# A change to a kernel

A Trainium2 kernel in raw Bass. Each change is traced through the code before it is run; then its result is given, and at the end why.

## The inputs

The reference program's inputs, by name, type and shape:

~~~text
x: float32 [8, 256, 128]
ctx_1024: float32 [8, 64, 128]
mask_SxS2_if1: int32 [256, 64]
mask_BxS2_bk0: bool [8, 64]
L0_xattn_w_sim: float32 [384]
L0_xattn_b_sim: float32 [1]
L0_xattn_W_qv: float32 [512, 128]
L0_xattn_b_qv: float32 [128]
L0_ffn_gate_w: float32 [128, 8]
L0_ffn_gate_b: float32 [8]
L0_ffn_w1: float32 [8, 128, 512]
L0_ffn_b1: float32 [8, 512]
L0_ffn_w2: float32 [8, 512, 128]
L0_ffn_b2: float32 [8, 128]
L1_xattn_Wq: float32 [128, 128]
L1_xattn_bq: float32 [128]
L1_xattn_Wk: float32 [128, 128]
L1_xattn_bk: float32 [128]
L1_xattn_Wv: float32 [128, 128]
L1_xattn_bv: float32 [128]
L1_xattn_Wo: float32 [128, 128]
L1_xattn_bo: float32 [128]
L1_ffn_bn_gamma: float32 [128]
L1_ffn_bn_beta: float32 [128]
L1_ffn_w_q: float32 [2048, 128]
L1_ffn_keys_p: float32 [8, 32, 2, 128]
L1_ffn_down: float32 [8192, 128]
L1_ffn_up: float32 [8192, 128]
L2_xattn_q_w: float32 [128, 128]
L2_xattn_q_b: float32 [128]
L2_xattn_kv_w: float32 [128, 256]
L2_xattn_kv_b: float32 [256]
L2_xattn_proj_w: float32 [128, 128]
L2_xattn_proj_b: float32 [128]
L2_ffn_router_w0: float32 [128, 32]
L2_ffn_wg0: float32 [32, 128, 64]
L2_ffn_wu0: float32 [32, 128, 64]
L2_ffn_wd0: float32 [32, 64, 128]
L2_ffn_router_w1: float32 [128, 32]
L2_ffn_wg1: float32 [32, 128, 64]
L2_ffn_wu1: float32 [32, 128, 64]
L2_ffn_wd1: float32 [32, 64, 128]
L3_xattn_Wq: float32 [128, 1024]
L3_xattn_bq: float32 [1024]
L3_xattn_Wk: float32 [128, 1024]
L3_xattn_bk: float32 [1024]
L3_xattn_Wv: float32 [128, 1024]
L3_xattn_bv: float32 [1024]
L3_xattn_Wo: float32 [1024, 128]
L3_xattn_bo: float32 [128]
L3_xattn_ln_gamma: float32 [128]
L3_xattn_ln_beta: float32 [128]
L3_ffn_gate_w: float32 [64, 128]
L3_ffn_gate_bias: float32 [64]
L3_ffn_We_gate: float32 [64, 128, 64]
L3_ffn_We_up: float32 [64, 128, 64]
L3_ffn_We_down: float32 [64, 64, 128]
L3_ffn_Ws_gate: float32 [128, 64]
L3_ffn_Ws_up: float32 [128, 64]
L3_ffn_Ws_down: float32 [64, 128]
~~~

## The kernel

This version passes the check below. Parts that the changes do not touch are left out, as marked.

~~~python
from contextlib import ExitStack
import concourse.bass as bass
from concourse import mybir
F32 = mybir.dt.float32
F32R = mybir.dt.float32r
BF16 = mybir.dt.bfloat16
I32 = mybir.dt.int32
U32 = mybir.dt.uint32
U8 = mybir.dt.uint8
ALU = mybir.AluOpType
ACT = mybir.ActivationFunctionType
AX = mybir.AxisListType
P = 128
D = 128
B, S, C = 8, 256, 64
T = B * S
NT = T // P
BLK = 512
NB = T // BLK
TPB = BLK // P
H = 16
HC = H * C
# ... lines 23 to 40 left out
    def settle(self, ins):
        self.mark(ins)
        self.wait()
# ... lines 44 to 58 left out
COLS = {}
ROWS = {}
def _place(table, names):
    at = 0
# ... lines 63 to 70 left out
class Core:
# ... lines 72 to 79 left out
        self.XN = sb("XN", [P, NT, D])
        self.XT = sb("XT", [P, T])
        self.RA = sb("RA", [P, 12288])
        self.RB = sb("RB", [P, 16384])
        self.RC = sb("RC", [P, 8448])
        self.RW = sb("RW", [P, 4096])
        self.identf = sb("identf", [P, P])
# ... lines 87 to 92 left out
        self.before = sb("before", [P, G3 * G3])
        self.gates = sb("gates", [P, 2 * E2 + E3])
        self.eps = sb("eps", [P, 1])
        self.cols = sb("cols", [P, NCOLS])
        self.rows = sb("rows", [P, NROWS])
        self.ctxT = sb("ctxT", [P, B * C])
# ... lines 99 to 101 left out
        self.PS = ctx.enter_context(nc.psum_tensor("PS", [P, 8, BLK], F32))
        self.PB = self.PS[:].bitcast(BF16)
    def rounded(self, name, region, at, width, partitions=P):
# ... lines 105 to 114 left out
    def col(self, name, k=0):
        at, _ = COLS[name]
        return self.cols[:, at + k:at + k + 1]
    def row(self, name):
        at, width = ROWS[name]
        return self.rows[:, at:at + width]
def over(ap, axis, n):
    ap = ap.unsqueeze(axis)
    shape = list(ap.shape)
    shape[axis] = n
    return ap.broadcast_to(shape)
# ... lines 126 to 133 left out
        self.xt_ready = k.sem(f"{name}_xt_ready")
# ... lines 135 to 139 left out
def norm_vector(dve, k, nm, own, loaded=None, between=None):
    st, mom = k.stats, k.mom
    mean2, dif, m2, difsq, var, mean, std, rstd = (mom[:, j, :] for j in range(8))
    if not nm.counted:
        for t in range(NT):
            if loaded and t % TPB == 0:
                dve.wait_ge(loaded[t // TPB], 16)
            own.mark(dve.bn_stats(st[:, t, :], nm.src[:, t, :]))
        own.wait()
    own.mark(dve.tensor_tensor(mean2, st[:, :, 1], st[:, :, 4], ALU.add))
    own.mark(dve.tensor_tensor(dif, st[:, :, 1], st[:, :, 4], ALU.subtract))
    own.settle(dve.tensor_tensor(m2, st[:, :, 2], st[:, :, 5], ALU.add))
    own.mark(dve.tensor_scalar(mean, mean2, 0.5, None, ALU.mult))
    own.settle(dve.scalar_tensor_tensor(difsq, dif, D / 4.0, dif, ALU.mult, ALU.mult))
    dve.tensor_tensor(var, difsq, m2, ALU.add).then_inc(nm.var_ready, 1)
    if between:
        between()
    dve.wait_ge(nm.std_ready, 1)
    own.settle(dve.reciprocal(rstd, std))
    for t in range(NT):
        dve.tensor_scalar(k.XN[:, t, :], nm.src[:, t, :], mean[:, t:t + 1], rstd[:, t:t + 1],
                          ALU.subtract, ALU.mult).then_inc(nm.xn_ready, 1)
def norm_scalar(act, k, nm, first=None, high=None):
    act.wait_ge(nm.var_ready, 1)
    act.activation(k.mom[:, 6, :], k.mom[:, 4, :], ACT.Sqrt, bias=k.eps[:, 0:1],
                   scale=1.0 / D).then_inc(nm.std_ready, 1)
# ... lines 166 to 174 left out
    def __init__(self, k, name, src, region, at, counted=False):
# ... lines 176 to 186 left out
def norm_tensor(pe, k, nm, behind=None):
    for t in range(NT):
        pe.wait_ge(nm.xn_ready, t + 1)
        mm = pe.transpose(k.PS[:, t // TPB, bass.ts(t % TPB, P)], k.XN[:, t, :], k.identf[:])
# ... lines 191 to 196 left out
def setup(k):
# ... lines 198 to 204 left out
    k.l2f_loaded, k.l3x_loaded = k.lasting_sem("l2f_loaded"), k.lasting_sem("l3x_loaded")
# ... lines 206 to 219 left out
    with nc.Block() as block:
        @block.sync
        def _(sp):
# ... lines 223 to 226 left out
        def _(pool):
# ... lines 228 to 265 left out
    own.settle(pool.affine_select(out=k.identb[:], in_=k.identb[:], compare_op=ALU.not_equal, fill=1.0, base=0,
                                  pattern=[[-1, P]], channel_multiplier=1))
    pool.wait_ge(k.zeroed, 3)
    own.settle(pool.affine_select(out=k.head16[:], in_=k.head16[:], compare_op=ALU.is_ge, fill=0.0, base=0,
                                  pattern=[[-(P // H), H]], channel_multiplier=1))
    own.settle(pool.affine_select(out=k.head16[:], in_=k.head16[:], compare_op=ALU.is_ge, fill=0.0,
                                  base=P // H - 1, pattern=[[P // H, H]], channel_multiplier=-1))
# ... lines 273 to 277 left out
    own.settle(pool.affine_select(out=k.before[:], in_=k.before[:], compare_op=ALU.is_gt, fill=0.0, base=0,
                                  pattern=[[1, G3], [-1, G3]], channel_multiplier=0))
class Pieces:
    def __init__(self, k, name, region, at, pieces, rows=P):
# ... lines 282 to 292 left out
    def pair(self, at, width=P):
        return self.cut(at, width)[1:]
class Split:
# ... lines 296 to 298 left out
    def round(self, act, span):
        whole, high, rest = span
        act.activation(rest, whole, ACT.Copy).then_inc(self.rounded, 1)
    def subtract(self, pool, n, span):
        whole, high, rest = span
# ... lines 304 to 306 left out
    def finish(self, act, n, span):
        whole, high, rest = span
# ... lines 309 to 312 left out
    for _ in range(times):
        pe.matmul(k.PS[:, bank, 0:P], k.identf[:], k.identf[:], start=True, stop=True)
def similarity_attention(k):
    nc, PS, RB = k.nc, k.PS, k.RB
    nm = Norm(k, "l0x", k.X)
# ... lines 318 to 326 left out
    max_ready, shifted, exped = k.sem("l0x_max_ready"), k.sem("l0x_shifted"), k.sem("l0x_exped")
# ... lines 328 to 350 left out
    SIM, MT, BC, HC = 4, 6, 6, 7
    sim_ps = PS[:, SIM:SIM + 2, :].rearrange("p a (t c) -> p (a t) c", c=C)
    q2 = qmax.rearrange("p (b j) -> p j b", j=2)
    with nc.Block() as block:
        @block.sync
        def _(sp):
            loads(sp, k)
        @block.gpsimd
        def _(pool):
# ... lines 360 to 372 left out
        def _(dve):
# ... lines 374 to 424 left out
        def _(act):
# ... lines 426 to 436 left out
            for q in range(NB):
                act.wait_ge(at_turned, q + 1)
                act.activation(AT[:, bass.ts(q, BLK)], PS[0:C, q, :], ACT.Copy).then_inc(at_ready, 1)
            for q in range(NB):
                act.wait_ge(hq_done, q + 1)
                act.wait_ge(f3_ready, q + 1)
                act.activation(HQ[:, bass.ts(q, BLK)], PS[:, q, :], ACT.Copy).then_inc(hq_ready, 1)
# ... lines 444 to 450 left out
        def _(pe):
# ... lines 452 to 454 left out
            for t in range(NT):
                b = t // 2
                if t % TPB == 0:
                    pe.wait_ge(nm.xt_ready, t // TPB + 1)
# ... lines 459 to 506 left out
    def __init__(self, gate, up, down, bias=0.0, spread=None, fresh=True):
        self.gate, self.up, self.down, self.bias = gate, up, down, bias
        self.spread, self.fresh = spread, fresh
        self.rows = gate[0].shape[1]
# ... lines 511 to 524 left out
        self.first, self.jobs, self.needs = first, jobs, needs
# ... lines 526 to 528 left out
class Experts:
    GATE, UP, ACC, TURN = 0, 2, 6, 7
    def __init__(self, k, name, passes, func, nm, ring, later=None):
        self.k, self.passes, self.func = k, passes, func
        self.nm, self.XH, self.XL, self.later = nm, nm.XH, nm.XL, later
        region, at = ring
# ... lines 535 to 546 left out
        self.out_added = k.sem(f"{name}_out_added")
# ... lines 548 to 556 left out
        rest = k.rounded(f"{name}_hid_rest", "RB", 5 * BLK, 5 * BLK)
# ... lines 558 to 596 left out
def experts_tensor(pe, e, r, extra=None):
    k, K, PS = e.k, e.K, e.k.PS
    def down(j, c, st):
        pe.wait_ge(e.hidden_ready, j * K + c + 1)
        rows = slice(0, st.rows)
# ... lines 602 to 607 left out
    def block(j, i, g, steps, before):
# ... lines 609 to 614 left out
        for c, st in enumerate(steps):
# ... lines 616 to 620 left out
            product3(pe, PS[0:st.rows, e.GATE + c % e.gates, :], st.gate, x, True, True).then_inc(e.gate_ready, 1)
            if st.up is not None:
# ... lines 623 to 625 left out
                product3(pe, PS[0:st.rows, e.UP + c % 2, :], st.up, x, True, True).then_inc(e.up_ready, 1)
# ... lines 627 to 649 left out
def experts_scalar(act, e, r):
    PS, K = e.k.PS, e.K
    def copy_sum(blocks):
        act.wait_ge(e.down_done, blocks * K)
        act.activation(e.OT, PS[:, e.ACC, :], ACT.Copy).then_inc(e.acc_read, 1)
    def round_hidden(j, c, st):
        act.wait_ge(e.weighted, j * K + c + 1)
        wait_user(act, e.down_done, e.slot_user(j, c))
        act.activation(e.HIGH[c][0:st.rows, :], e.HID[c][0:st.rows, :], ACT.Copy).then_inc(e.rounded, 1)
    def block(j, i, g, steps, before):
        for c, st in enumerate(steps):
# ... lines 661 to 664 left out
            act.activation(gate, gate, e.func, bias=st.bias).then_inc(e.acted, 1)
# ... lines 666 to 680 left out
def experts_vector(dve, e, count=True):
    k, PS, K = e.k, e.k.PS, e.K
    place = lambda slots, c, st: slots[c][0:st.rows, :]
    def add_sum(block, i):
        dve.wait_ge(e.out_turned, block)
        x = k.X[:, bass.ts(i, TPB), :].rearrange("p t d -> p (t d)")
        dve.tensor_tensor(x, x, PS[:, e.TURN, :], ALU.add).then_inc(e.out_added, 1)
# ... lines 688 to 691 left out
    def block(j, i, g, steps, before):
        for c, st in enumerate(steps):
            m = j * K + c
            rows = slice(0, st.rows)
# ... lines 696 to 699 left out
            if st.up is not None:
# ... lines 701 to 705 left out
                else:
                    dve.tensor_tensor(product, factor, up, ALU.mult).then_inc(e.multiplied, 1)
# ... lines 708 to 711 left out
            dve.tensor_tensor(place(e.HID, c, st), factor, PS[rows, e.GATE + c % e.gates, :],
                              ALU.mult).then_inc(e.weighted, 1)
# ... lines 714 to 721 left out
def experts_sync(sp, e, r, between=None):
    k = e.k
    for q in range(NB):
        sp.wait_ge(r.wt_ready, q + 1)
        sp.dma_start(r.kept[:, bass.ts(q, BLK)], r.WT[:, bass.ts(q, BLK)]).then_inc(r.kept_ready[q], 16)
    for at, (g, i, c, n) in enumerate(e.spread_steps()):
# ... lines 728 to 733 left out
        rows = over(r.kept[first:first + count, bass.ts(i, BLK)], 0, P // count)
        sp.dma_start(e.ring[n % SLOTS], rows).then_inc(e.spread_loaded[n % SLOTS], 16)
        if between and n == 9:
            between(g * NB + i)
def experts_gpsimd(pool, e):
    def block(j, i, g, steps, before):
        for c, st in enumerate(steps):
            pool.wait_ge(e.rounded, j * e.K + c + 1)
            wait_user(pool, e.down_done, e.slot_user(j, c))
            hid, high, rest = (slots[c][0:st.rows, :] for slots in (e.HID, e.HIGH, e.REST))
            pool.tensor_tensor(rest, hid, high, ALU.subtract).then_inc(e.hidden_ready, 1)
# ... lines 745 to 748 left out
class Route:
    LOGITS, TURN = 4, 4
    def __init__(self, k, name, experts, groups):
        self.k, self.E, self.G, self.R = k, experts, groups, NT * groups
        n = NT * groups * experts
        RB = k.RB
        self.rows = lambda at: RB[:, at:at + n].rearrange("p (r e) -> p r e", e=experts)
        self.L, self.W, self.T1, self.T2 = (self.rows(at) for at in (0, 1024, 2048, 3072))
        self.top = RB[:, 5632:5632 + 8 * self.R].rearrange("p (r j) -> p r j", j=8)
        self.at = RB[:, 5888:5888 + 8 * self.R].bitcast(U32).rearrange("p (r j) -> p r j", j=8)
# ... lines 759 to 761 left out
        self.kept = k.nc.dram_tensor(f"{name}_kept", (groups * experts, T), F32, kind="Internal").ap()
        self.kept_ready = [k.sem(f"{name}_kept_ready{q}") for q in range(NB)]
        self.logits_ready = k.sem(f"{name}_logits_ready")
        self.shifted = k.sem(f"{name}_route_shifted")
# ... lines 766 to 770 left out
def route_logits(pe, k, r, nm, gate, b):
    w = r.G * r.E
    pe.wait_ge(nm.xt_ready, b + 1)
    for t in range(TPB * b, TPB * (b + 1)):
        mm = pe.matmul(r.logits[:, bass.ts(t, w)], k.XT[:, bass.ts(t, P)], gate, start=True, stop=True)
    if b == NB - 1:
        mm.then_inc(r.logits_ready, 1)
def route_top2(dve, k, r, own, bias, renormalise):
# ... lines 779 to 787 left out
    dve.tensor_tensor(r.W, r.L, r.top[:, :, 0:1].broadcast_to([P, r.R, r.E]), ALU.subtract).then_inc(r.shifted, 1)
# ... lines 789 to 804 left out
    dve.tensor_tensor(r.W, r.W, over(r.rz, 2, r.E), ALU.mult).then_inc(r.w_ready, 1)
def route_exp(act, r):
    act.wait_ge(r.shifted, 1)
# ... lines 808 to 812 left out
        mm = pe.transpose(k.PS[0:r.G * r.E, r.TURN + t // TPB, bass.ts(t % TPB, P)], w, k.identf[:])
        if t % TPB == TPB - 1:
            mm.then_inc(r.w_turned, 1)
def route_store(act, k, r):
    for q in range(NB):
        act.wait_ge(r.w_turned, q + 1)
        act.activation(r.WT[:, bass.ts(q, BLK)], k.PS[0:r.G * r.E, r.TURN + q, :], ACT.Copy).then_inc(r.wt_ready, 1)
def gelu_experts(k):
    nm, r = SplitNorm(k, "l0f", k.X, "RB", 8320, counted=True), Route(k, "l0f", E0, 1)
# ... lines 822 to 829 left out
    with k.nc.Block() as block:
        @block.sync
        def _(sp):
            experts_sync(sp, ex, r)
        @block.gpsimd
        def _(pool):
# ... lines 836 to 838 left out
        def _(dve):
# ... lines 840 to 844 left out
        def _(act):
# ... lines 846 to 850 left out
        def _(pe):
# ... lines 852 to 854 left out
def narrow_attention(k, n, wa, mask, per_tile, before=None, ahead=None):
    nc, PS, RB = k.nc, k.PS, k.RB
    nm = Norm(k, f"l{n}x", k.X, counted=(n == 1))
    s = lambda what: k.sem(f"l{n}x_{what}")
    vec, gps, bv_loaded = s("vector"), s("gpsimd"), s("bv_loaded")
    v_ready, v_biased, v_placed, k_ready, k_placed = s("v_ready"), s("v_biased"), s("v_placed"), s("k_ready"), s("k_placed")
    bk_masked, q_ready, q_stored, biased = s("bk_masked"), s("q_ready"), s("q_stored"), s("biased")
    score_ready, shifted, exped, p_turned, p_stored = s("score_ready"), s("shifted"), s("exped"), s("p_turned"), s("p_stored")
    pv_ready, scaled, out_ready, out_added = s("pv_ready"), s("scaled"), s("out_ready"), s("out_added")
    wq, wk, wv, wo = (wa[:, m, :] for m in range(4))
# ... lines 865 to 867 left out
    QT = RB[:, 6144:8192]
    SS = [RB[:, 8192 + HC * r:8192 + HC * (r + 1)] for r in range(4)]
    PT = [RB[:, 12288 + HC * r:12288 + HC * (r + 1)] for r in range(2)]
# ... lines 871 to 876 left out
    TURN, PV, OUT, KB = 4, 6, 7, 7
    score = [PS[:, 2 * r:2 * r + 2, :].rearrange("p a f -> p (a f)") for r in range(2)]
    turn_ps = PS[:, TURN:TURN + 2, :].rearrange("p a f -> p (a f)")
    v_ps = turn_ps.rearrange("p (b t e) -> p b t e", b=B, t=4)
    heads = lambda a: a.rearrange("p (h c) -> p h c", c=C)
    scale = (D // H) ** -0.5
    with nc.Block() as block:
        @block.sync
        def _(sp):
            sp.dma_start(bv, k.dram[f"bv{n}"].broadcast_to([P, D])).then_inc(bv_loaded, 16)
# ... lines 887 to 889 left out
        def _(dve):
            own = Tally(dve, vec)
            dve.tensor_scalar(masked_bk, k.head8[:], k.col(f"bk{n}"), None, ALU.mult).then_inc(bk_masked, 1)
            norm_vector(dve, k, nm, own)
            dve.wait_ge(bv_loaded, 16)
            dve.wait_ge(v_ready, B)
            for h in range(2):
                half = slice(h * B // 2, (h + 1) * B // 2)
                dve.tensor_tensor(Vb[:, half].rearrange("p b t e -> p b (t e)"),
                                  v_ps[:, half].rearrange("p b t e -> p b (t e)"), over(bv, 1, B // 2),
                                  ALU.add).then_inc(v_biased, 1)
            dve.wait_ge(nm.xn_ready, NT)
            dve.tensor_tensor(k.X[:], k.X[:], over(k.row(f"bo{n}"), 1, NT), ALU.add).then_inc(biased, 1)
            def normalise(t):
# ... lines 904 to 907 left out
                dve.tensor_tensor(oT[t % 2], rec[t % 2], PS[:, PV, 0:P], ALU.mult).then_inc(scaled, 1)
            def add_out(t):
# ... lines 910 to 912 left out
                dve.tensor_tensor(k.X[:, t, :], k.X[:, t, :], PS[:, OUT, 0:D], ALU.add).then_inc(out_added, 1)
            for t in range(NT):
                dve.wait_ge(score_ready, t + 1)
# ... lines 916 to 918 left out
                dve.tensor_tensor(heads(SS[t % 4]), heads(score[t % 2]), over(top[t % 2], 2, C),
                                  ALU.subtract).then_inc(shifted, 1)
# ... lines 921 to 934 left out
        def _(act):
            act.wait_ge(bk_masked, 1)
            act.wait_ge(k_ready, 1)
            for h in range(H // 2):
                act.activation(Kh[:, :, h, :], PS[:, KB, :].rearrange("p (b c) -> p b c", b=B), ACT.Identity,
                               bias=masked_bk[:, h:h + 1], scale=k.head8[:, h:h + 1]).then_inc(k_placed, 1)
            act.wait_ge(nm.var_ready, 1)
            act.activation(k.mom[:, 6, :], k.mom[:, 4, :], ACT.Sqrt, bias=k.eps[:, 0:1],
                           scale=1.0 / D).then_inc(nm.std_ready, 1)
            act.preload_act_table(ACT.Exp)
            def store_x(q):
                act.wait_ge(nm.xt_turned, q + 1)
                act.activation(k.XT[:, bass.ts(q, BLK)], PS[:, q, :], ACT.Copy).then_inc(nm.xt_ready, 1)
            def store_q(q):
                act.wait_ge(q_ready, q + 1)
                act.activation(QT[:, bass.ts(q, BLK)], PS[:, PV + q % 2, :], ACT.Identity,
                               bias=k.col(f"bq{n}")).then_inc(q_stored, 1)
# ... lines 952 to 956 left out
            def exp(t):
                act.wait_ge(shifted, t + 1)
                act.activation(SS[t % 4], SS[t % 4], ACT.Exp, scale=scale).then_inc(exped, 1)
# ... lines 960 to 965 left out
            for t in range(NT):
# ... lines 967 to 969 left out
                act.activation(PT[t % 2], turn_ps, ACT.Copy).then_inc(p_stored, 1)
# ... lines 971 to 977 left out
        def _(pool):
            k.clear_last(pool)
            pool.wait_ge(nm.xn_ready, NT)
            for h in range(2):
                half = slice(h * B // 2, (h + 1) * B // 2)
                pool.wait_ge(v_biased, h + 1)
                for u in range(2):
                    m = over(over(k.vmask[:, u, :], 1, 4), 1, B // 2)
                    pool.tensor_tensor(V[:, half, :, u, :], Vb[:, half], m, ALU.mult).then_inc(v_placed, 1)
# ... lines 987 to 990 left out
        def _(pe):
            pe.wait_ge(k.att_loaded, 64)
            pe.wait_ge(k.masks_made, 2)
            pe.matmul(PS[:, KB, :], wk, k.ctxT[:], start=True, stop=True).then_inc(k_ready, 1)
            for b in range(B):
# ... lines 996 to 998 left out
                mm.then_inc(v_ready, 1)
            def make_q(q):
                pe.wait_ge(nm.xt_ready, q + 1)
                if q == 1:
                    pe.wait_ge(k_placed, H // 2)
                if q >= 2:
                    pe.wait_ge(q_stored, q - 1)
                pe.matmul(PS[:, PV + q % 2, :], wq, k.XT[:, bass.ts(q, BLK)], start=True,
                          stop=True).then_inc(q_ready, 1)
            norm_tensor(pe, k, nm, behind=make_q)
            def scores(t):
                b = t // 2
                pe.wait_ge(q_stored, t // TPB + 1)
                if t >= 2:
                    pe.wait_ge(shifted, t - 1)
                for h in range(2):
                    rows = slice(64 * h, 64 * h + 64)
                    pe.matmul(score[t % 2][:, bass.ts(h, BLK)], QT[rows, bass.ts(t, P)], Kf[rows, b, :], start=True,
                              stop=False)
                for h in range(2):
                    m = mask[:, t % 2, :] if per_tile else mask[:, b, :]
                    mm = pe.matmul(heads(score[t % 2][:, bass.ts(h, BLK)]), k.identb[:], over(m, 1, H // 2),
                                   start=False, stop=True)
                mm.then_inc(score_ready, 1)
            def turn(t):
                pe.wait_ge(exped, t + 1)
                if t >= 1:
                    pe.wait_ge(p_stored, t)
# ... lines 1027 to 1029 left out
            def values(t):
                pe.wait_ge(p_stored, t + 1)
# ... lines 1032 to 1043 left out
            def output(t):
                pe.wait_ge(scaled, t + 1)
                if t >= 1:
                    pe.wait_ge(out_added, t)
                pe.matmul(PS[:, OUT, 0:D], oT[t % 2], wo, start=True, stop=True).then_inc(out_ready, 1)
            for q in range(NB):
                pe.wait_ge(nm.xt_ready, q + 1)
# ... lines 1051 to 1054 left out
            pe.wait_ge(q_stored, NB)
# ... lines 1056 to 1068 left out
def product_keys(k):
    nc, PS, RA, RB, RC = k.nc, k.PS, k.RA, k.RB, k.RC
    nm = Norm(k, "l1f", k.X, counted=True)
# ... lines 1072 to 1078 left out
    m_ready, out_ready, out_added = s("m_ready"), s("out_ready"), s("out_added")
# ... lines 1080 to 1093 left out
    mv, bstd, brstd, scale, shift, tmp = (k.mom[:, j, 0:2] for j in range(6))
    OUT, SP, Z, WF = 6, 7, 6, 7
# ... lines 1096 to 1100 left out
    with nc.Block() as block:
        @block.vector
        def _(dve):
            own = Tally(dve, vec)
            norm_vector(dve, k, nm, own)
            for q in range(NB):
                dve.wait_ge(nm.xt_ready, q + 1)
# ... lines 1108 to 1114 left out
            dve.tensor_tensor(shift[:, 0:1], k.col("beta"), tmp[:, 0:1], ALU.subtract).then_inc(bn_ready, 1)
# ... lines 1116 to 1127 left out
            def weigh(n, r, q):
# ... lines 1129 to 1132 left out
                dve.tensor_tensor(M[r].rearrange("p (c t) -> p c t", c=8), gt.rearrange("p (c t) -> p c t", c=8),
                                  zT[:, :, bass.ts(n, P)], ALU.mult).then_inc(m_ready, 1)
            def add_out(n):
                dve.wait_ge(out_ready, n + 1)
                dve.tensor_tensor(k.X[:, n, :], k.X[:, n, :], PS[:, OUT, 0:D], ALU.add).then_inc(out_added, 1)
            def step(n, t, q):
# ... lines 1139 to 1144 left out
                for h in range(NH):
                    dve.wait_ge(sig_ready, n * NH + h + 1)
                    dve.scalar_tensor_tensor(A[h], A[h], v8[:, h, 7:8], SG[h % 2], ALU.is_ge,
                                             ALU.mult).then_inc(g_ready, 1)
# ... lines 1149 to 1160 left out
        def _(act):
            act.wait_ge(wf_ready, 1)
            act.activation(Wf, PS[:, WF, :], ACT.Copy).then_inc(wf_stored, 1)
            norm_scalar(act, k, nm)
            act.wait_ge(bn_var, 1)
            act.activation(bstd[:, 0:1], mv[:, 1:2], ACT.Sqrt, bias=k.eps[:, 0:1]).then_inc(bn_std, 1)
            act.wait_ge(bn_ready, 1)
            def gelu(m, c, q):
                act.wait_ge(z_ready, m + 1)
                act.activation(zT[:, c, bass.ts(q, BLK)], PS[:, Z + c % 2, :], ACT.Gelu).then_inc(z_stored, 1)
            def batch_normed(n, r):
                if known(n, 2):
                    act.wait_ge(s_ready, n - 1)
                act.activation(xb[r], k.XT[:, bass.ts(n, P)], ACT.Identity, bias=shift[:, 0:1],
                               scale=scale[:, 0:1]).then_inc(xb_ready, 1)
            def store_s(n, r):
# ... lines 1177 to 1179 left out
                act.activation(Ssb[r], PS[:, SP, :], ACT.Copy).then_inc(s_stored, 1)
# ... lines 1181 to 1205 left out
        def _(pool):
            k.clear_last(pool)
            def step(n, t, q):
                r = t % 2
                pool.wait_ge(s_stored, n + 1)
                for h in range(NH):
                    if known(n, 1):
                        pool.wait_ge(g_turned, (n - 1) * NH + h + 1)
                    pool.tensor_tensor(*pair_scores(r, h), ALU.add).then_inc(added, 1)
            run_tiles(pool, step)
        @block.tensor
        def _(pe):
# ... lines 1218 to 1223 left out
            pe.wait_ge(nm.xt_ready, NB)
# ... lines 1225 to 1241 left out
            def output(n, r):
                pe.wait_ge(m_ready, n + 1)
                if known(n, 1):
                    pe.wait_ge(out_added, n)
# ... lines 1246 to 1249 left out
            def step(n, t, q):
# ... lines 1251 to 1254 left out
                if not last:
                    if known(n, 2):
                        pe.wait_ge(out_added, n - 1)
# ... lines 1258 to 1275 left out
def attention_2(k):
    def load(sp):
        sp.wait_ge(k.l0f_loaded, 48)
        for g in range(2):
            for n, m in enumerate("gud"):
                sp.dma_start(k.RA[:, 6144 * g + 2048 * n:6144 * g + 2048 * (n + 1)],
                             k.dram[f"w{m}2_{g}"]).then_inc(k.l2f_loaded, 16)
# ... lines 1283 to 1287 left out
def silu_experts(k):
    nm, r = SplitNorm(k, "l2f", k.X, "RB", 8320, counted=True), Route(k, "l2f", E2, 2)
# ... lines 1290 to 1294 left out
    def jobs(j, i, g, c):
# ... lines 1296 to 1301 left out
    for g, w in enumerate((k.l2f_first, second)):
        passes.append([Step(*(w.pair(m * n + c * P) for m in range(3)), spread=(E2 * g + 2 * c, 2))
# ... lines 1304 to 1306 left out
    with k.nc.Block() as block:
        @block.sync
        def _(sp):
            def load(j):
                if j == NB:
                    sp.wait_ge(ex.acc_read, NB)
                    for n, m in enumerate("qkvo"):
                        sp.dma_start(k.RA[:, bass.ts(n, 1024)], k.dram[f"w{m}3"]).then_inc(k.l3x_loaded, 16)
            sp.wait_ge(k.l2f_loaded, 96)
            experts_sync(sp, ex, r, between=load)
        @block.gpsimd
        def _(pool):
# ... lines 1319 to 1321 left out
        def _(dve):
# ... lines 1323 to 1327 left out
        def _(act):
# ... lines 1329 to 1333 left out
        def _(pe):
            norm_tensor(pe, k, nm, behind=lambda b: route_logits(pe, k, r, nm, k.gates[:, 0:2 * E2], b))
            experts_tensor(pe, ex, r)
class PostNorm:
    def __init__(self, k):
        self.k, self.nm, self.shifted = k, Norm(k, "l3y", k.XN, turn=False, counted=True), k.sem("l3y_shifted")
    def vector(self, dve, own, out_added):
        k = self.k
        dve.wait_ge(out_added, NT)
        norm_vector(dve, k, self.nm, own)
        dve.wait_ge(self.nm.xn_ready, NT)
        own.settle(dve.tensor_tensor(k.XN[:], k.XN[:], over(k.row("ln_gamma"), 1, NT), ALU.mult))
        dve.wait_ge(self.shifted, 1)
        dve.tensor_tensor(k.X[:], k.X[:], k.XN[:], ALU.add)
    def scalar(self, act):
        norm_scalar(act, self.k, self.nm)
    def gpsimd(self, pool):
        k = self.k
        pool.tensor_tensor(k.X[:], k.X[:], over(k.row("ln_beta"), 1, NT), ALU.add).then_inc(self.shifted, 1)
def attention_3(k):
    nc, PS, RA, RB, RW = k.nc, k.PS, k.RA, k.RB, k.RW
# ... lines 1355 to 1379 stand in the diff
        @block.sync
        def _(sp):
            sp.wait_ge(k.keys_loaded, 64)
            sp.wait_ge(k.att_loaded, 64)
            sp.dma_start(k.RC[:, 0:4096], k.dram["wg3"]).then_inc(k.l3f_loaded, 16)
            sp.dma_start(k.RC[:, 4096:8192], k.dram["wu3"]).then_inc(k.l3f_loaded, 16)
            sp.dma_start(k.RC[:, 8192:8256], k.dram["wgs3"]).then_inc(k.l3f_loaded, 16)
            sp.dma_start(k.RC[:, 8256:8320], k.dram["wus3"]).then_inc(k.l3f_loaded, 16)
            sp.dma_start(k.RC[0:FH, 8320:8448], k.dram["wds3"]).then_inc(k.l3f_loaded, 16)
            sp.wait_ge(out_added, NT)
            sp.dma_start(k.RB[:, 12288:16384], k.dram["wd3"]).then_inc(k.l3d_loaded, 16)
# ... lines 1391 to 1397 stand in the diff
            def add_out(t):
# ... lines 1399 to 1405 stand in the diff
                dve.reciprocal(rec[t % 4], tot[t % 4]).then_inc(summed, 1)
            for t in range(NT):
                dve.wait_ge(score_ready, t + 1)
                if t >= 4:
                    dve.wait_ge(p_turned, t - 3)
# ... lines 1411 to 1420 stand in the diff
                    add_out(t - 3)
                if t >= 4:
                    own.mark(count_tile(dve, k, k.XN, t - 4, out_added, t - 3, None))
            total(NT - 1)
            for t in range(NT - 3, NT):
                add_out(t)
                own.mark(count_tile(dve, k, k.XN, t - 1, out_added, t, None))
            own.settle(count_tile(dve, k, k.XN, NT - 1, out_added, NT, None))
            post.vector(dve, own, out_added)
        @block.scalar
        def _(act):
            act.wait_ge(nm.var_ready, 1)
# ... lines 1433 to 1474 stand in the diff
                act.activation(PT, turn_ps, ACT.Copy).then_inc(p_stored, 1)
                if t + 2 < NT:
                    exp(t + 2)
                    ahead.round(act, ahead.span((t + 2) // 4, (t + 2) % 4))
                ahead.finish(act, t, ahead.span(t // 4, t % 4))
            post.scalar(act)
        @block.gpsimd
        def _(pool):
            k.clear_last(pool)
            for t in range(NT):
                pool.wait_ge(summed, t + 1)
                pool.tensor_tensor(heads(SS[t % 4]), heads(SS[t % 4]), over(rec[t % 4], 2, C),
                                   ALU.mult).then_inc(normed, 1)
                ahead.subtract(pool, t, ahead.span(t // 4, t % 4))
            post.gpsimd(pool)
# ... lines 1490 to 1534 stand in the diff
                pe.wait_ge(normed, t + 1)
                if t >= 1:
                    pe.wait_ge(p_stored, t)
                for c in range(8):
                    mm = pe.transpose(turn_ps[:, bass.ts(c, P)], SS[t % 4][:, bass.ts(c, P)], k.identf[:])
# ... lines 1540 to 1575 stand in the diff
def route_grouped(dve, k, r, own):
    full = lambda a: a.rearrange("p r e -> p (r e)")
    tokens = lambda a: full(a).rearrange("p (t e) -> p t e", e=E3)
    groups = lambda a: full(a).rearrange("p (g e) -> p g e", e=GE)
    four = lambda a: full(a).rearrange("p (t g h) -> p t g h", g=G3, h=G3)
    small = k.RB[:, 8320:8320 + 8 * NT * G3].rearrange("p (n g) -> p n g", n=8)
    total, rank, low = (small[:, n, :] for n in range(3))
    pg = lambda a: a.rearrange("p (t g) -> p t g", g=G3)
    dve.wait_ge(r.exped, 1)
    own.settle(dve.tensor_tensor(tokens(r.L), tokens(r.W), over(k.row("gate_bias"), 1, NT), ALU.add))
    def halves(a):
        pairs = a.rearrange("p (m two) -> p m two", two=2)
# ... lines 1588 to 1599 left out
    own.settle(dve.tensor_tensor(total, best, second, ALU.add))
    mine, others = over(pg(total), 3, G3), over(pg(total), 2, G3)
    own.mark(dve.tensor_tensor(four(r.T1), others, mine, ALU.is_gt))
    own.settle(dve.tensor_tensor(four(r.T2), others, mine, ALU.is_equal))
    own.settle(dve.tensor_tensor(full(r.T2).rearrange("p (t n) -> p t n", t=NT),
                                 full(r.T2).rearrange("p (t n) -> p t n", t=NT), over(k.before[:], 1, NT), ALU.mult))
    own.settle(dve.tensor_tensor(full(r.T1), full(r.T1), full(r.T2), ALU.add))
    own.settle(dve.tensor_reduce(rank, groups(r.T1), AX.X, ALU.add))
    own.settle(dve.tensor_scalar(low, rank, TG - 0.5, FAR, ALU.is_gt, ALU.mult))
    own.settle(dve.tensor_tensor(groups(r.T1), groups(r.L), over(low, 2, GE), ALU.add))
# ... lines 1610 to 1616 left out
    own.settle(dve.tensor_tensor(full(r.W), full(r.W), full(r.T1), ALU.mult))
    z, rz = r.z[:, 0:NT], r.rz[:, 0:NT]
    own.settle(dve.tensor_reduce(z, tokens(r.W), AX.X, ALU.add))
    own.settle(dve.tensor_scalar(z, z, 1e-20, None, ALU.add))
    own.settle(dve.reciprocal(rz, z))
    own.settle(dve.tensor_scalar(rz, rz, 2.5, None, ALU.mult))
    dve.tensor_tensor(tokens(r.W), tokens(r.W), over(rz, 2, E3), ALU.mult).then_inc(r.w_ready, 1)
def grouped_experts(k):
    nm, r = SplitNorm(k, "l3f", k.X, "RA", 5376), Route(k, "l3f", E2, 2)
    n = E3 * FH
    tail = Pieces(k, "l3f_tail", "RC", 7168, [(1024, "RA", 0)])
    down = Pieces(k, "l3f_down", "RB", 12288, [(n, "RA", 1024)])
    own_in = Pieces(k, "l3f_own_in", "RC", 2 * n, [(2 * FH, "RA", 5120)])
    own_down = Pieces(k, "l3f_own_down", "RC", 2 * n + 2 * FH, [(D, "RA", 5248)], FH)
    pair = lambda at: k.l3f_first.pair(at) if at < 7168 else tail.pair(at - 7168)
# ... lines 1632 to 1639 left out
    def jobs(j, i, g, c):
# ... lines 1641 to 1645 left out
    with k.nc.Block() as block:
        @block.sync
        def _(sp):
            ov = k.out.rearrange("b (j p) d -> p (b j) d", p=P)
            def store(q):
                sp.wait_ge(ex.out_added, q + 1)
# ... lines 1652 to 1660 left out
        def _(pool):
# ... lines 1662 to 1665 left out
        def _(dve):
# ... lines 1667 to 1671 left out
        def _(act):
# ... lines 1673 to 1681 left out
        def _(pe):
# ... lines 1683 to 1693 left out
def layouts(v):
# ... lines 1695 to 1697 left out
    pairs = lambda w: c(w.reshape(-1, 2, D, FH).transpose(2, 0, 3, 1).reshape(D, -1))
    pairs_down = lambda w: c(w.reshape(-1, 2, FH, D).transpose(2, 1, 0, 3).reshape(P, -1))
    ctx = v["ctx_1024"]
    a["x"] = c(v["x"].reshape(T, D))
    a["ctxT"] = c(ctx.reshape(B * C, D).T)
    a["ctxK"] = c(ctx.transpose(1, 0, 2))
    a["Wqv"] = c(v["L0_xattn_W_qv"].reshape(4, D, D).transpose(1, 0, 2))
    a["w1_0"] = c(v["L0_ffn_w1"].transpose(1, 0, 2))
    a["w2_0"] = c(v["L0_ffn_w2"].reshape(E0, K0, P, D).transpose(2, 0, 1, 3))
# ... lines 1707 to 1709 left out
    kv = v["L2_xattn_kv_w"]
    a["wa2"] = c(np.stack([v["L2_xattn_q_w"], kv[:, :D], kv[:, D:], v["L2_xattn_proj_w"]], axis=1))
    a["bv1"] = c(v["L1_xattn_bv"].reshape(1, D))
    a["bv2"] = c(v["L2_xattn_kv_b"][D:].reshape(1, D))
    a["mask1"] = c(v["mask_SxS2_if1"].reshape(2, P, C).transpose(1, 0, 2))
    a["mask2"] = c(v["mask_BxS2_bk0"].reshape(1, B * C)).view(np.int32)
    a["w_q"] = c(v["L1_ffn_w_q"].reshape(2 * NH, P, D).transpose(1, 0, 2).reshape(P, 2 * NH * D))
    a["keysT"] = c(v["L1_ffn_keys_p"].transpose(3, 2, 0, 1).reshape(P, 2 * NH * NK))
    a["downT"] = c(v["L1_ffn_down"][:NE].T)
    a["up"] = c(v["L1_ffn_up"][:NE].reshape(NE // P, P, D).transpose(1, 0, 2).reshape(P, NE // P * D))
    for g in range(2):
        a[f"wg2_{g}"] = pairs(v[f"L2_ffn_wg{g}"])
# ... lines 1722 to 1728 stand in the diff
    a["wu3"] = pairs(v["L3_ffn_We_up"])
    a["wd3"] = pairs_down(v["L3_ffn_We_down"])
    a["gw3"] = c(v["L3_ffn_gate_w"].T)
    a["wgs3"] = c(v["L3_ffn_Ws_gate"])
    a["wus3"] = c(v["L3_ffn_Ws_up"])
    a["wds3"] = c(v["L3_ffn_Ws_down"])
    col = lambda z: z.reshape(-1, P).T
    kb = v["L2_xattn_kv_b"]
    a["cols"] = c(np.concatenate([col(z) for z in (
        v["L0_xattn_w_sim"], v["L0_ffn_b1"].reshape(-1), v["L1_xattn_bq"], v["L1_xattn_bk"],
        v["L1_ffn_bn_gamma"], v["L1_ffn_bn_beta"], v["L2_xattn_q_b"], kb[:D], v["L3_xattn_bq"],
        v["L3_xattn_bk"], v["L3_xattn_bv"])], axis=1))
    a["rows"] = c(np.concatenate([v["L0_xattn_b_qv"], v["L1_xattn_bo"], v["L2_xattn_proj_b"], v["L3_xattn_bo"],
# ... lines 1742 to 1744 left out
def kernel(**inputs):
# ... lines 1746 to 1754 left out
    out = nc.dram_tensor("out_x", (B, S, D), _mybir.dt.float32, kind="ExternalOutput").ap()
# ... lines 1756 to 1758 left out
~~~

## The check

Each version is built for the chip and then run in the instruction-level simulator with its race detector on. The run must end, and the outputs must be finite and agree with the reference within bounds. A version can fail by a data race, a semaphore race, a deadlock, NaN or inf, wrong values, a read of memory that it has not written, or a refusal by the build. The simulator fills memory that was never written with NaN and refuses most reads of bytes that still belong to an earlier tile.

## Change 1, to the kernel above

~~~diff
--- before.py
+++ after.py
@@ -1355,25 +1355,28 @@
     nm, post = Norm(k, "l3x", k.X, counted=True), PostNorm(k)
     s = lambda what: k.sem(f"l3x_{what}")
     vec, biased = s("vector"), s("biased")
-    v_ready, v_stored, k_ready, k_stored = s("v_ready"), s("v_stored"), s("k_ready"), s("k_stored")
-    vw_ready, vw_stored = s("vw_ready"), (s("vw_stored_scalar"), s("vw_stored_vector"))
-    q_ready, q_stored, score_ready, shifted = s("q_ready"), s("q_stored"), s("score_ready"), s("shifted")
+    folded, rest_made = s("query_weights_folded"), s("rest_made")
+    k_ready, k_stored = s("k_ready"), s("k_stored")
+    m_ready, m_stored = s("m_ready"), (s("m_stored_scalar"), s("m_stored_vector"))
+    v_ready, v_stored, vw_ready, vw_stored = s("v_ready"), s("v_stored"), s("vw_ready"), s("vw_stored")
+    score_ready, shifted = s("score_ready"), s("shifted")
     exped, summed, normed, p_turned, p_stored = s("exped"), s("summed"), s("normed"), s("p_turned"), s("p_stored")
     out_ready, out_added = s("out_ready"), s("out_added")
     wq, wk, wv, wo = (RA[:, bass.ts(n, 1024)].rearrange("p (c m) -> p c m", c=8) for n in range(4))
     KT = RB[:, 0:4096].rearrange("p (c n) -> p c n", c=8)
     VT = RB[:, 4096:8192].rearrange("p (c n) -> p c n", c=8)
     VW = RB[:, 8192:16384].rearrange("p (b j d) -> p b j d", b=B, d=D)
-    QT = [RA[:, 4096 + 2048 * r:6144 + 2048 * r].rearrange("p (c q) -> p c q", c=8) for r in range(2)]
-    SS = [RA[:, 1024:2048], RA[:, 2048:3072], RW[:, 0:HC], RW[:, HC:2 * HC]]
+    VW_unit = RB[:, 8192:16384].rearrange("p (b h i f) -> p b i h f", b=B, h=2, i=2)
+    MK = [RA[:, 4096:8192].rearrange("p (c n) -> p c n", c=8), KT]
+    SS = [RA[:, 1024:2048], RA[:, 0:1024], RW[:, 0:HC], RW[:, HC:2 * HC]]
     PT = RW[:, 2 * HC:3 * HC]
     top, tot, rec = ([RW[:, at + H * r:at + H * (r + 1)] for r in range(4)] for at in (3584, 3648, 3712))
-    TURN, OUT, Q = 4, 6, 7
+    rest = RW[:, 3776:3777]
+    TURN, OUT = 4, 6
     pair = lambda n: PS[:, n:n + 2, :].rearrange("p a f -> p (a f)")
-    score, turn_ps, vw_ps = [pair(0), pair(2)], pair(TURN), [pair(4), pair(6)]
+    score, turn_ps = [pair(0), pair(2)], pair(TURN)
+    vw_ps, out_ps = PS[:, TURN:TURN + 2, 0:2 * D], [PS[:, OUT + r, 0:D] for r in range(2)]
     heads = lambda a: a.rearrange("p (h c) -> p h c", c=C)
-    JOBS = 4
-    query_bank = lambda b, j: 6 + j % 2 if b < 2 else Q
     k.l3f_first = Pieces(k, "l3f_first", "RC", 0, [(3584, "RA", 8192), (3584, "RD", 0)])
     ahead = Ahead(k, "l3f_first", [k.l3f_first.cut(at, 1792) for at in range(0, 7168, 1792)], 448, k.l3f_loaded, 80)
     with nc.Block() as block:
@@ -1391,7 +1394,17 @@
         @block.vector
         def _(dve):
             own = Tally(dve, vec)
-            norm_vector(dve, k, nm, own)
+            def fold_queries():
+                dve.wait_ge(k.l3x_loaded, 64)
+                own.settle(dve.tensor_tensor(wq[:, :, 1:D], wq[:, :, 1:D], over(wq[:, :, 0], 2, D - 1),
+                                             ALU.subtract))
+                at, _ = COLS["bq3"]
+                dve.tensor_copy(wq[:, :, 0], k.cols[:, at:at + 8]).then_inc(folded, 1)
+                dve.tensor_scalar(rest, k.identf[:, 0:1], -1.0, 1.0, ALU.mult, ALU.add).then_inc(rest_made, 1)
+            norm_vector(dve, k, nm, own, between=fold_queries)
+            for c in range(8):
+                dve.wait_ge(m_ready, c + 1)
+                dve.tensor_copy(MK[1][:, c, :], PS[:, 3 + 2 * (c % 2), :]).then_inc(m_stored[1], 1)
             dve.wait_ge(nm.xt_turned, NB)
             dve.wait_ge(nm.xn_ready, NT)
             dve.tensor_tensor(k.XN[:], k.XN[:], over(k.row("bo3"), 1, NT), ALU.add).then_inc(biased, 1)
@@ -1399,7 +1412,7 @@
                 dve.wait_ge(out_ready, t + 1)
                 if t == 0:
                     dve.wait_ge(biased, 1)
-                dve.tensor_tensor(k.XN[:, t, :], k.XN[:, t, :], PS[:, OUT, 0:D], ALU.add).then_inc(out_added, 1)
+                dve.tensor_tensor(k.XN[:, t, :], k.XN[:, t, :], out_ps[t % 2], ALU.add).then_inc(out_added, 1)
             def total(t):
                 dve.wait_ge(exped, t + 1)
                 own.settle(dve.tensor_reduce(tot[t % 4], heads(SS[t % 4]), AX.X, ALU.add))
@@ -1411,10 +1424,6 @@
                 own.settle(dve.tensor_reduce(top[t % 4], heads(score[t % 2]), AX.X, ALU.max))
                 dve.tensor_tensor(heads(SS[t % 4]), heads(score[t % 2]), over(top[t % 4], 2, C),
                                   ALU.subtract).then_inc(shifted, 1)
-                if t < 2:
-                    for b in ((1,), (3, 5, 7))[t]:
-                        dve.wait_ge(vw_ready, b + 1)
-                        dve.tensor_copy(VW[:, b].rearrange("p j d -> p (j d)"), vw_ps[1]).then_inc(vw_stored[1], 1)
                 if t >= 1:
                     total(t - 1)
                 if t >= 3:
@@ -1433,42 +1442,44 @@
             act.activation(k.mom[:, 6, :], k.mom[:, 4, :], ACT.Sqrt, bias=k.eps[:, 0:1],
                            scale=1.0 / D).then_inc(nm.std_ready, 1)
             act.preload_act_table(ACT.Exp)
+            def store_m(c):
+                act.wait_ge(m_ready, c + 1)
+                act.activation(MK[0][:, c, :], PS[:, 2 + 2 * (c % 2), :], ACT.Copy).then_inc(m_stored[0], 1)
             for c in range(8):
-                act.wait_ge(v_ready, c + 1)
-                act.activation(VT[:, c, :], PS[:, 4 + c % 2, :], ACT.Identity,
-                               bias=k.col("bv3", c)).then_inc(v_stored, 1)
                 act.wait_ge(k_ready, c + 1)
                 act.activation(KT[:, c, :], PS[:, 6 + c % 2, :], ACT.Identity,
                                bias=k.col("bk3", c)).then_inc(k_stored, 1)
+                if c >= 1:
+                    store_m(c - 1)
+            store_m(7)
+            act.wait_ge(rest_made, 1)
             for q in range(NB):
                 act.wait_ge(nm.xt_turned, q + 1)
-                act.activation(k.XT[:, bass.ts(q, BLK)], PS[:, q, :], ACT.Copy).then_inc(nm.xt_ready, 1)
-            def store_q(b, j):
-                act.wait_ge(q_ready, b * JOBS + j + 1)
-                for c in range(2):
-                    ins = act.activation(QT[b % 2][:, 2 * j + c, :], PS[:, query_bank(b, j), bass.ts(c, S)],
-                                         ACT.Identity, bias=k.col("bq3", 2 * j + c))
-                ins.then_inc(q_stored, 1)
+                act.activation(k.XT[:, bass.ts(q, BLK)], PS[:, q, :], ACT.Identity, bias=k.identf[:, 0:1],
+                               scale=rest).then_inc(nm.xt_ready, 1)
+            def store_v(c):
+                act.wait_ge(v_ready, c + 1)
+                act.activation(VT[:, c, :], PS[:, 4 + c % 4, :], ACT.Identity,
+                               bias=k.col("bv3", c)).then_inc(v_stored, 1)
+            def store_vw(n):
+                act.wait_ge(vw_ready, n + 1)
+                act.activation(VW_unit[:, n // 2, n % 2], vw_ps, ACT.Copy).then_inc(vw_stored, 1)
             def exp(t):
                 act.wait_ge(shifted, t + 1)
                 act.activation(SS[t % 4], SS[t % 4], ACT.Exp, scale=64 ** -0.5).then_inc(exped, 1)
-            for j in range(JOBS):
-                store_q(0, j)
-            for b in range(0, B, 2):
-                act.wait_ge(vw_ready, b + 1)
-                act.activation(VW[:, b].rearrange("p j d -> p (j d)"), vw_ps[0], ACT.Copy).then_inc(vw_stored[0], 1)
-                if b == 2:
+            for c in range(8):
+                store_v(c)
+                if c == 3:
                     exp(0)
             exp(1)
-            for j in range(JOBS):
-                store_q(1, j)
+            for n in range(2):
+                store_vw(n)
             act.wait_ge(ahead.loaded, ahead.count)
             for t in range(2):
                 ahead.round(act, ahead.span(0, t))
             for t in range(NT):
-                if t // 2 + 2 < B:
-                    for j in (2 * (t % 2), 2 * (t % 2) + 1):
-                        store_q(t // 2 + 2, j)
+                if t + 2 < 2 * B:
+                    store_vw(t + 2)
                 act.wait_ge(p_turned, t + 1)
                 if t >= 1:
                     act.wait_ge(out_ready, t)
@@ -1490,45 +1501,49 @@
         @block.tensor
         def _(pe):
             pe.wait_ge(k.l3x_loaded, 64)
+            def query_keys(c):
+                pe.wait_ge(k_stored, c + 1)
+                if c == 0:
+                    pe.wait_ge(folded, 1)
+                if c >= 2:
+                    for m in range(2):
+                        pe.wait_ge(m_stored[m], c - 1)
+                for h in range(2):
+                    rows = slice(64 * h, 64 * h + 64)
+                    mm = pe.matmul(PS[:, 2 + 2 * (c % 2) + h, :], wq[rows, c, :], KT[rows, c, :], start=True, stop=True)
+                mm.then_inc(m_ready, 1)
             for c in range(8):
-                if c >= 2:
-                    pe.wait_ge(v_stored, c - 1)
-                pe.matmul(PS[:, 4 + c % 2, :], wv[:, c, :], k.ctxT[:], start=True, stop=True).then_inc(v_ready, 1)
                 if c >= 2:
                     pe.wait_ge(k_stored, c - 1)
                 pe.matmul(PS[:, 6 + c % 2, :], wk[:, c, :], k.ctxT[:], start=True, stop=True).then_inc(k_ready, 1)
+                if c >= 1:
+                    query_keys(c - 1)
+            query_keys(7)
+            for m in range(2):
+                pe.wait_ge(m_stored[m], 7)
             norm_tensor(pe, k, nm)
-            def make_q(b, j):
-                if b == 0 and j >= 2:
-                    pe.wait_ge(q_stored, j - 1)
-                if b == 1 and j >= 2:
-                    pe.wait_ge(q_stored, JOBS + j - 1)
-                if b >= 2:
-                    pe.wait_ge(q_stored, b * JOBS + j)
-                for c in range(2):
-                    mm = pe.matmul(PS[:, query_bank(b, j), bass.ts(c, S)], wq[:, 2 * j + c, :],
-                                   k.XT[:, bass.ts(b, S)], start=True, stop=True)
-                mm.then_inc(q_ready, 1)
             def scores(t):
-                b = t // 2
                 if t >= 2:
                     pe.wait_ge(shifted, t - 1)
-                for c in range(8):
-                    pe.wait_ge(q_stored, b * JOBS + c // 2 + 1)
-                    for h in range(2):
-                        rows = slice(64 * h, 64 * h + 64)
-                        mm = pe.matmul(score[t % 2][:, BLK * h + C * c:BLK * h + C * (c + 1)],
-                                       QT[b % 2][rows, c, bass.ts(t % 2, P)], KT[rows, c, bass.ts(b, C)],
-                                       start=True, stop=True)
+                for h in range(2):
+                    mm = pe.matmul(score[t % 2][:, bass.ts(h, BLK)], k.XT[:, bass.ts(t, P)],
+                                   MK[h][:, :, bass.ts(t // 2, C)], start=True, stop=True)
                 mm.then_inc(score_ready, 1)
-            def fold(b):
-                if b >= 2:
-                    pe.wait_ge(vw_stored[b % 2], b // 2)
-                for jj in range(4):
+            def value(c):
+                if c >= 4:
+                    pe.wait_ge(v_stored, c - 3)
+                pe.matmul(PS[:, 4 + c % 4, :], wv[:, c, :], k.ctxT[:], start=True, stop=True).then_inc(v_ready, 1)
+            def fold(n):
+                b, i = n // 2, n % 2
+                if n >= 1:
+                    pe.wait_ge(vw_stored, n)
+                if n >= 3:
+                    pe.wait_ge(p_stored, n - 2)
+                for jj in range(2):
                     for h in range(2):
                         for half in range(2):
-                            rows, j, c = slice(64 * h, 64 * h + 64), 4 * h + jj, 2 * jj + half
-                            mm = pe.matmul(vw_ps[b % 2][64 * half:64 * half + 64, bass.ts(j, D)],
+                            rows, c = slice(64 * h, 64 * h + 64), 4 * i + 2 * jj + half
+                            mm = pe.matmul(vw_ps[64 * half:64 * half + 64, h, bass.ts(jj, D)],
                                            VT[rows, c, bass.ts(b, C)], wo[rows, c, :], start=True, stop=True)
                 mm.then_inc(vw_ready, 1)
             def turn(t):
@@ -1540,36 +1555,30 @@
                 mm.then_inc(p_turned, 1)
             def output(t):
                 pe.wait_ge(p_stored, t + 1)
-                if t >= 1:
-                    pe.wait_ge(out_added, t)
+                if t >= 2:
+                    pe.wait_ge(out_added, t - 1)
                 for j in range(8):
-                    mm = pe.matmul(PS[:, OUT, 0:D], PT[:, bass.ts(j, P)], VW[:, t // 2, j, :],
+                    mm = pe.matmul(out_ps[t % 2], PT[:, bass.ts(j, P)], VW[:, t // 2, j, :],
                                    start=(j == 0), stop=(j == 7))
                 mm.then_inc(out_ready, 1)
-            pe.wait_ge(k_stored, 8)
-            pe.wait_ge(nm.xt_ready, 1)
-            for j in range(JOBS):
-                make_q(0, j)
+            for m in range(2):
+                pe.wait_ge(m_stored[m], 8)
+            pe.wait_ge(nm.xt_ready, 2)
+            scores(0)
             pe.wait_ge(nm.xt_ready, NB)
-            fold(0)
-            scores(0)
             scores(1)
-            pe.wait_ge(q_stored, JOBS)
-            for b in range(1, B):
-                fold(b)
-            for m in range(2):
-                pe.wait_ge(vw_stored[m], B // 2)
-            for j in range(JOBS):
-                make_q(1, j)
+            for c in range(8):
+                value(c)
+            pe.wait_ge(v_stored, 8)
+            for n in range(2):
+                fold(n)
             for t in range(NT):
+                if t + 2 < 2 * B:
+                    fold(t + 2)
                 if t + 2 < NT:
                     scores(t + 2)
-                jobs = (2 * (t % 2), 2 * (t % 2) + 1) if t // 2 + 2 < B else ()
-                for j in jobs[:1]:
-                    make_q(t // 2 + 2, j)
+                pe.wait_ge(vw_stored, min(t + 3, 2 * B))
                 turn(t)
-                for j in jobs[1:]:
-                    make_q(t // 2 + 2, j)
                 if t >= 1:
                     output(t - 1)
             output(NT - 1)
@@ -1722,7 +1731,8 @@
         a[f"wu2_{g}"] = pairs(v[f"L2_ffn_wu{g}"])
         a[f"wd2_{g}"] = pairs_down(v[f"L2_ffn_wd{g}"])
     a["router2"] = c(np.concatenate([v["L2_ffn_router_w0"], v["L2_ffn_router_w1"]], axis=1))
-    for m in "qkv":
+    a["wq3"] = c(v["L3_xattn_Wq"].reshape(D, 8, P).transpose(2, 1, 0).reshape(P, 8 * D))
+    for m in "kv":
         a[f"w{m}3"] = c(v[f"L3_xattn_W{m}"])
     a["wo3"] = c(v["L3_xattn_Wo"].reshape(8, P, D).transpose(1, 0, 2).reshape(P, 8 * D))
     a["wg3"] = pairs(v["L3_ffn_We_gate"])
~~~

### Trace

1. Hunks in order.
- Declarations: new semaphores `folded`, `rest_made`, `m_ready`, `m_stored[0..1]`, one `vw_stored`. `MK[0]` = RA 4096:8192, `MK[1]` = `KT`. `SS[1]` moves to RA 0:1024. `rest` = RW 3776. `vw_ps` = banks 4-5, columns 0:256. `out_ps` = banks 6, 7.
- DVE: `fold_queries` rewrites `wq`; eight copies from banks 3/5 into `MK[1]`.
- `add_out` reads `out_ps[t % 2]`.
- DVE `VW` copies removed.
- ACT: `store_m` (banks 2/4), `XT` store with scale and bias, `store_v` (banks 4-7), `store_vw`; `store_q` removed.
- PE: `query_keys`, new `scores`, `value`, `fold(n)`.
- PE: `output` and the main order.
- Host: `wq3` laid out as [head dim, chunk, d].

2. Arithmetic. `XN` rows have zero mean, so x0 = -sum of x_d for d ≥ 1. Subtracting `wq[:, :, 0]` from columns 1:D is then exact, and column 0 takes `bq3`. `rest` = 1 - identf[:,0] zeroes partition 0 of `XT` and the bias sets it to 1. Columns of `score`: 512h + 64c, as in the removed code. `VW_unit` index i=n%2, h, f=(jj,d) gives j = 4h+2i+jj, and c = 4i+2jj+half matches the old c = 2·(2i+jj)+half. The values agree.

3. `wq` rewrite. DVE waits `l3x_loaded` 64 (four DMAs × 16). The subtract reads column 0 and is settled before `tensor_copy` writes it. `query_keys(0)` waits `folded` 1. `rest` is read after `act.wait_ge(rest_made, 1)`. Both are ordered.

4. K/M phase.
- K matmul c writes bank 6+c%2 after `k_stored` c-1.
- `query_keys(c)` writes banks 2,3 (even c) or 4,5 (odd c) after both `m_stored` ≥ c-1, which covers the copies of c-2. The two row halves go to different banks.
- Does DVE overwrite `KT[:, c]` early? It waits `m_ready` c+1, raised by the second matmul. The Trainium skill, "TensorE: Matmul & The Clock Gate", states matmuls end in program order, so both reads are done. ACT's write of that chunk precedes through `k_stored` c+1.
- Deadlock? ACT first needs `var_ready`, raised before `between()`. DVE's `xn_ready` increments precede its `m_ready` waits, and PE reaches `norm_tensor` only after `query_keys(7)`. No cycle forms.

5. `norm_tensor` writes banks 0-3. `m_stored` ≥ 7 covers c=6, the last reader of banks 2,3; c=7 uses 4,5. `scores(0)` (banks 0,1) waits `xt_ready` 2, `scores(1)` (banks 2,3) waits 4; both follow `m_stored` 8. `value(0..3)` write banks 4-7: 4,5 are free by `m_stored` 8, and 6,7 by `k_stored` 8 in `query_keys(7)`. `value(4..7)` wait `v_stored` 1..4. `fold(0)` follows `v_stored` 8.

6. `SS` aliases. `SS[0]` lies over `wk`, `SS[1]` over `wq`. Their first writes follow `score_ready` 1 and 2, raised by matmuls later than every `wk` and `wq` read. `wv` (RA 2048:3072) is no longer overlaid. `MK[0]` sits on the old `QT` bytes, below `l3f_first` at 8192.

7. Banks 4,5 shared by `fold` and `turn`.
- `fold(n)` waits `vw_stored` n. For n = t+2 ≥ 3 it waits `p_stored` t, the copy of `turn(t-1)`. `fold(2)` precedes `turn(0)`.
- `turn(t)` waits `vw_stored` min(t+3,16): 3 at t=0, 16 at t=13..15.
- Does ACT's `store_vw(t+2)` collide with `turn(t-1)`? It waits `vw_ready` t+3, raised by later matmuls.
- Inside `fold`, consecutive matmuls into one bank share the row half h; a change of h changes the bank.
- `output(t)` reads folds 2b and 2b+1 ≤ t+1; PE has waited `vw_stored` ≥ t+3 or 16.

8. Deadlock in the loop, t=5: PE `fold(7)` needs `vw_stored` 7 (ACT trip 4, `store_vw(6)`) and `p_stored` 5 (ACT trip 4). ACT trip 4 needs `p_turned` 5 and `out_ready` 4, both from PE trip 4 (`turn(4)`, `output(3)`). `output(3)` needs `out_added` 2, from `add_out(1)` in DVE trip 4, which needs `score_ready` 5 (PE trip 2). At the start `exp(0)` needs `score_ready` 1, raised before any `value`. `scores(2)` needs `shifted` 1. Every wait points backwards.

9. Banks 6,7. `output(t)` waits `out_added` t-1, which covers `add_out(t-2)` on the same bank. `output(0)` and `output(1)` follow `v_stored` 8, so ACT's reads of banks 6,7 are over. `PT` is rewritten after `out_ready` t.

10. Waits lost with the weaker `output` wait: `out_added` t became t-1. What leaned on the old chain? `top`, `tot`, `rec` have four slots. `rec[t%4]` is rewritten by `total(t)` in DVE trip t+1; Pool read it for t-4. DVE trip t+1 waits `p_turned` t-2, and `turn(t-3)` waited `normed` t-2, which covers Pool's t-4. `top[t%4]` and `tot` stay on DVE behind `own.settle`. `exp(t+2)` is ordered by `shifted`. Nothing is uncovered.

11. `ahead` writes RC in place, RA from 8192 and RD, and waits on `k.l3f_loaded` and its own semaphores; none of the new regions overlaps RC or RA 8192 upward. The lines for RD and `Ahead` are left out. The `wd3` DMA into RB 12288:16384 overwrites `VW` for b ≥ 4 after `out_added` 16, which follows `output(15)`, itself after `vw_stored` 16.

12. Same-engine neighbours. DVE: the copy into `wq[:, :, 0]` and the `rest` write touch different bytes. ACT's `VW_unit` writes are disjoint: 16 × 512 elements = 8192. `store_m(c)` reads bank 2 or 4 while DVE reads 3 or 5, different banks. `k.XN += bo3` still waits `xt_turned` 4.

13. Operand legality.
- `query_keys`: stationary [64,128], moving [64,512], both starting at partition 0 or 64; the output is one bank of 512 fp32.
- `scores`: moving `MK[h][:, :, 64 columns]` is 8×64 = 512 with later steps inside the row.
- `store_vw` reads `vw_ps` [128,2,256] with a step of one bank; the Trainium skill, "SBUF — State Buffer", records ScalarE PSUM reads of that kind landing in the next bank of the same partition, which is intended. The destination has the same shape [128,2,256].
- The broadcast subtract has [128,8,127] on all operands, all starting at partition 0. Scale and bias are both fp32 [128,1].
- `COLS["bq3"]` has width 8, as used by the old `k.col("bq3", 2*j+c)`. No space grows.

14. Semaphore counts. Each new semaphore is raised by a single engine: `m_ready` 8, each `m_stored` 8, `vw_ready` 16, `vw_stored` 16. The largest waits equal these totals.

15. Weighing. No race, cycle or illegal operand was found, and the algebra is exact up to rounding of the zero mean. The riskiest new access is `fold(t+2)` writing banks 4,5 between turns, closed by `pe.wait_ge(p_stored, n - 2)` and `pe.wait_ge(vw_stored, min(t + 3, 2 * B))`. The version is expected to pass.

Verdict before the run: it passes the check (chance of passing: 80 in 100).

### Result

The version passed the check. It also gave the right result on a Trainium2 chip.

## Why change 1 passed

A near version failed with a data race:

~~~text
PsumBankConflict: PSUM bank conflict (core 0): PE WRITE(PS) and the earlier Activation READ(PS) both use PSUM bank 6, partitions 0-31, and nothing orders them: the earlier instruction is Activation instruction #973 and engine PE is only synchronized with Activation instructions through #969.
Prior Instruction I-11060 : ACT Activation wait:S[l3x_vw_ready]>=4 out=[dt.float32@RB_set+9472:[[16384, 128], [512, 2], [1, 256]]] in=[dt.float32@PS_set+3072:[[4096, 128], [512, 2], [1, 256]], 0, 1, 0] func=ActivationFunctionType.Copy  update:S[l3x_vw_stored]++1
[cut]
~~~

From that version to this one:

~~~diff
--- before.py
+++ after.py
@@ -1376,5 +1376,5 @@
     pair = lambda n: PS[:, n:n + 2, :].rearrange("p a f -> p (a f)")
     score, turn_ps = [pair(0), pair(2)], pair(TURN)
-    vw_ps, out_ps = PS[:, 6:8, 0:2 * D], [PS[:, OUT, (2 + r) * D:(3 + r) * D] for r in range(2)]
+    vw_ps, out_ps = PS[:, TURN:TURN + 2, 0:2 * D], [PS[:, OUT + r, 0:D] for r in range(2)]
     heads = lambda a: a.rearrange("p (h c) -> p h c", c=C)
     k.l3f_first = Pieces(k, "l3f_first", "RC", 0, [(3584, "RA", 8192), (3584, "RD", 0)])
@@ -1538,4 +1538,6 @@
                 if n >= 1:
                     pe.wait_ge(vw_stored, n)
+                if n >= 3:
+                    pe.wait_ge(p_stored, n - 2)
                 for jj in range(2):
                     for h in range(2):
@@ -1554,5 +1556,4 @@
             def output(t):
                 pe.wait_ge(p_stored, t + 1)
-                pe.wait_ge(vw_stored, 2 * (t // 2) + 2)
                 if t >= 2:
                     pe.wait_ge(out_added, t - 1)
@@ -1573,8 +1574,9 @@
                 fold(n)
             for t in range(NT):
+                if t + 2 < 2 * B:
+                    fold(t + 2)
                 if t + 2 < NT:
                     scores(t + 2)
-                if t + 2 < 2 * B:
-                    fold(t + 2)
+                pe.wait_ge(vw_stored, min(t + 3, 2 * B))
                 turn(t)
                 if t >= 1:
~~~

The exposed place is PSUM bank sharing in the `t` loop. In the near version `vw_ps` and `out_ps` both lay in bank 6, at columns 0:256 and 256:512. The message's prior instruction waits `l3x_vw_ready` ≥ 4, so it is `store_vw(3)`, reading at offset 3072 = 6 × 512. The message as cut does not name the later write; in the loop only `fold` and `output` write bank 6, which leaves `output(0)`, issued in trip t=1 after `fold(3)`, whose wait `pe.wait_ge(vw_stored, 2 * (t // 2) + 2)` is only 2. `fold(4)` would have waited for 4.

The rule comes from the message and from the Trainium skill, "PSUM — Partial Sum Buffer": two engines on one bank and quadrant collide even on disjoint columns, so ordering goes by bank.

The passing version puts `vw_ps` in banks 4-5 and `out_ps` in banks 6 and 7, so in the loop ScalarE no longer reads an output bank. Banks 4-5 are shared with `turn_ps` instead, guarded twice. `pe.wait_ge(p_stored, n - 2)` holds `fold(t + 2)` until the copy of `turn(t - 1)` is done, and `pe.wait_ge(vw_stored, min(t + 3, 2 * B))` holds `turn(t)` until `store_vw(t + 2)` is done. No run is shown of this version without either wait, nor of the near version on a chip.

The trace in hindsight. Steps 7 and 9 decided it: step 7 closed banks 4-5 in both directions with the two waits, and step 9 cleared banks 6-7 through `out_added` t-1 and `v_stored` 8. The trace never set `store_vw` against `output` as users of one PSUM bank; the banks quoted in step 1 keep them apart.

Resting on left-out lines: step 5 (`norm_tensor`'s tail), step 11 (`Ahead`, RD), and step 13, which inferred the width 8 of `bq3` from old use. Steps 1 and 10 took RW 3776 and `Tally` as given. The pass settles these, and the rounding of the zero mean in step 2, for the test's inputs.

To carry over. When a change packs a new PSUM tensor into banks that another stage uses, list every TensorE write and every ScalarE or VectorE read or write per bank, not per column range. Check with real loop numbers that each access is ordered after the latest earlier one to that bank by each other engine.
